# A change to a kernel

A Trainium2 kernel in raw Bass. Each change is traced through the code before it is run; then its result is given, and at the end why.

## The inputs

From the reference program:

~~~python
kernel_name = 'mk_decoder_postln_d2_seqx_r8_e5da28'
~~~

The reference program's inputs, by name, type and shape:

~~~text
x: float32 [4, 512, 128]
ctx_1024: float32 [4, 154, 128]
mask_BxS2_ik1: int32 [4, 154]
L0_attn_qkv_weight: float32 [384, 128]
L0_attn_qkv_weight_mask: float32 [384, 128]
L0_attn_out_weight: float32 [128, 128]
L0_attn_out_weight_mask: float32 [128, 128]
L0_attn_out_bias: float32 [128]
L0_attn_out_bias_mask: float32 [128]
L0_xattn_ln1_g: float32 [128]
L0_xattn_ln1_b: float32 [128]
L0_xattn_ln2_g: float32 [128]
L0_xattn_ln2_b: float32 [128]
L0_xattn_Wq: float32 [128, 1024]
L0_xattn_Wkv: float32 [128, 2048]
L0_xattn_Wo: float32 [1024, 128]
L0_ffn_router_w: float32 [16, 128]
L0_ffn_router_bias: float32 [16]
L0_ffn_up_proj: float32 [16, 128, 64]
L0_ffn_gate_proj: float32 [16, 128, 64]
L0_ffn_down_proj: float32 [16, 64, 128]
L0_ffn_sh_gate: float32 [128, 128]
L0_ffn_sh_up: float32 [128, 128]
L0_ffn_sh_down: float32 [128, 128]
L1_attn_Wq: float32 [128, 1024]
L1_attn_Wk: float32 [128, 1024]
L1_attn_Wv: float32 [128, 1024]
L1_attn_Wbeta: float32 [128, 16]
L1_attn_b_beta: float32 [16]
L1_attn_Wout: float32 [1024, 128]
L1_xattn_Wx: float32 [128, 128]
L1_xattn_bx: float32 [128]
L1_xattn_Wy: float32 [128, 128]
L1_xattn_by: float32 [128]
L1_xattn_Wv: float32 [128, 128]
L1_xattn_bv: float32 [128]
L1_ffn_Wr: float32 [8, 128]
L1_ffn_W1: float32 [8, 128, 512]
L1_ffn_b1: float32 [8, 512]
L1_ffn_Wo: float32 [512, 128]
L1_ffn_bo: float32 [128]
L1_ffn_gamma: float32 [128]
L1_ffn_beta: float32 [128]
~~~

## The kernel

This version passes the check below. Parts that the changes do not touch are left out, as marked.

~~~python
from contextlib import ExitStack
import numpy as np
import concourse.bass as bass
from concourse import mybir
F32 = mybir.dt.float32
F16 = mybir.dt.float16
I32 = mybir.dt.int32
U32 = mybir.dt.uint32
ALU = mybir.AluOpType
ACT = mybir.ActivationFunctionType
AX = mybir.AxisListType.X
NB, T, D, TC = 4, 512, 128, 154
NK = TC + T
SEL = 1024.0
NT = NB * T // 128
SB0 = 16512
ARENA0 = SB0 + 4 * 4992
MAGIC = 0x5F3759DF
SHARED = {
# ... lines 20 to 25 stand in the diff
}
def weave(*streams):
    live = [[g, n, 0] for g, n in streams]
    while live:
        s = min(live, key=lambda s: (s[2] + 1) / s[1])
        s[2] += 1
        if next(s[0], StopIteration) is StopIteration:
            live.remove(s)
def part(gen, n):
    for _ in range(n):
        if next(gen, StopIteration) is StopIteration:
            return
        yield
def later(n, gen):
    for _ in range(n):
        yield
    yield from gen
def both(first, then):
    yield from first
    yield from then
def run(gen):
    for _ in gen:
        pass
def bc(a, n):
    return a.unsqueeze(2).broadcast_to([a.shape[0], a.shape[1], n])
class Lane:
    def __init__(self, e, sem, name):
        self.e, self.sem, self.name, self.n, self.passed = e, sem, name, 0, {}
    def wait_ge(self, name, value):
        if value > 0 and self.passed.get(name, 0) < value:
            self.passed[name] = value
            self.e.wait_ge(self.sem(name), value + SHARED.get(name, ("", 0))[1])
    def step(self):
        self.n += 1
        return self.sem(self.name), 1
    def wait_own(self):
        self.wait_ge(self.name, self.n)
class Ring:
    until, bank = {}, {}
    def __init__(self, size, base=0):
        self.size, self.base, self.at = size, base, 0
    def take(self, t, key, n, name, value):
        if self.at + n > self.size:
            self.at = 0
        b = self.base + self.at
        self.at = (self.at + n) % self.size
        for i in range(b, b + n):
            if i in self.until:
                t.wait_ge(*self.until[i])
            self.until[i] = (name, value)
        self.bank[key] = b
        return b
class Room:
    def __init__(self, nc, word):
        self.nc, self.word = nc, word
    def take(self, name, words, dt=F32, parts=128):
        n = words * (2 if dt == F16 else 1)
        t = self.nc.alloc_sbuf_tensor_at(name, [parts, n], dt, offset=ARENA0 + 4 * self.word, align_bytes=4)
        self.word += words
        assert self.word <= 48128, (name, self.word)
        return t[:]
def build(nc, io, phases=6):
    with ExitStack() as ctx:
        sems = {}
        def sem(name):
            name = SHARED.get(name, (name, 0))[0]
            if name not in sems:
                sems[name] = ctx.enter_context(nc.semaphore(name))
            return sems[name]
        PS = ctx.enter_context(nc.psum_tensor("ps", [128, 8, 512], F32))
        def at(name, shape, dt, word):
            return nc.alloc_sbuf_tensor_at(name, shape, dt, offset=SB0 + 4 * word)
        X = at("X", [128, NT, 128], F32, 0)
        XT = at("XT", [128, NB * T], F32, 2048)
        ident = at("ident", [128, 128], F32, 4096)
        ident16 = at("ident16", [128, 128], F16, 4224)
        ones = at("ones", [128, 128], F32, 4288)
        sq = at("sq", [128, 4, 128], F32, 4416)
        st = at("st", [128, 14, 4], F32, 4928)
        Ring.until, Ring.bank = {}, {}
        ring = Ring(6)
        bank = Ring.bank
        def xb(b):
            return X[:, 4 * b:4 * b + 4, :]
        def cols(b):
            return slice(T * b, T * b + T)
        def mm(e, out, lhsT, rhs, start=True, stop=True):
            return e.matmul(out, lhsT, rhs, start=start, stop=stop, skip_group_check=True)
        def copy(e, out, a):
            return e.activation(out, a, ACT.Copy)
        def stt(e, out, a, s, b, op0, op1):
            return e.scalar_tensor_tensor(out=out, in0=a, scalar=s, in1=b, op0=op0, op1=op1)
        def dma(e, name, out, in_):
            e.dma_start(out, in_).then_inc(sem(name), 16)
        def rsqrt_steps(v, x, y, a, b):
            e = v.e
            v.wait_own()
            e.tensor_scalar(a.bitcast(I32), x.bitcast(I32), 1, None, ALU.logical_shift_right).then_inc(*v.step())
            v.wait_own()
            e.tensor_scalar(y.bitcast(I32), a.bitcast(I32), -1.0, float(MAGIC), ALU.mult, ALU.add).then_inc(*v.step())
            for k in range(3):
                yield
                v.wait_own()
                e.tensor_tensor(a, y, y, ALU.mult).then_inc(*v.step())
                v.wait_own()
                stt(e, b, a, -0.5, x, ALU.mult, ALU.mult).then_inc(*v.step())
                yield
                v.wait_own()
                stt(e, y, b, 1.5, y, ALU.add, ALU.mult).then_inc(*v.step())
        def normalize(v, x, eps, done=None, out=None, k=0, fine=False):
            e = v.e
            out = x if out is None else out
            e.tensor_reduce(st[:, k, :], x, AX, ALU.add).then_inc(*v.step())
            v.wait_own()
            e.tensor_scalar(st[:, k + 1, :], st[:, k, :], 1.0 / D, None, ALU.mult).then_inc(*v.step())
            v.wait_own()
            e.tensor_tensor(out, x, bc(st[:, k + 1, :], D), ALU.subtract).then_inc(*v.step())
            yield
            v.wait_own()
            e.tensor_tensor(sq[:], out, out, ALU.mult).then_inc(*v.step())
            if fine:
                yield
            v.wait_own()
            e.tensor_reduce(st[:, k + 2, :], sq[:], AX, ALU.add).then_inc(*v.step())
            yield
            v.wait_own()
            e.tensor_scalar(st[:, k + 3, :], st[:, k + 2, :], 1.0 / D, eps, ALU.mult, ALU.add).then_inc(*v.step())
            for _ in rsqrt_steps(v, st[:, k + 3, :], st[:, k + 4, :], st[:, k + 5, :], st[:, k + 6, :]):
                if fine:
                    yield
            yield
            v.wait_own()
            last = e.tensor_tensor(out, out, bc(st[:, k + 4, :], D), ALU.mult)
            if done:
                last.then_inc(sem(done), 1)
            else:
                last.then_inc(*v.step())
        def transpose4(e, bk, src):
            for j in range(4):
                last = e.transpose(PS[:, bk, 128 * j:128 * j + 128], src[:, j, :], ident[:])
            return last
        def turn_tensor(t, s, b, banks=ring):
            bk = banks.take(t, ("turn", s, b), 1, "xt_" + s, b + 1)
            t.wait_ge("xr_" + s, b + 1)
            transpose4(t.e, bk, xb(b)).then_inc(sem("tp_" + s), 1)
        def turn_scalar(a, s, b):
            a.wait_ge("tp_" + s, b + 1)
            copy(a.e, XT[:, cols(b)], PS[:, bank["turn", s, b], :]).then_inc(sem("xt_" + s), 1)
        def add_vector(v, b, bk, done):
            v.e.tensor_tensor(xb(b), xb(b), PS[:, bk, :].rearrange("p (a b) -> p a b", a=4), ALU.add).then_inc(sem(done), 1)
        rA = Room(nc, 9352)
        a_oT = [rA.take(f"a_oT{k}", 512) for k in range(2)]
        a_oq = [rA.take(f"a_oq{k}", 512).rearrange("p (q n) -> p q n", q=4) for k in range(2)]
        a_wo, a_wom = rA.take("a_wo", 128), rA.take("a_wom", 128)
        a_bo, a_bom = rA.take("a_bo", 128), rA.take("a_bom", 128)
        a_w, a_wm = rA.take("a_w", 1152), rA.take("a_wm", 1152)
        a_cst = rA.take("a_cst", 4)
        a_HI = [rA.take(f"a_HI{k}", 256, F16) for k in range(2)]
        a_QS = [rA.take(f"a_QS{k}", 256, F16) for k in range(4)]
        a_KS = [rA.take(f"a_KS{k}", 256, F16) for k in range(4)]
        a_VA = [rA.take(f"a_VA{k}", 2048).rearrange("p (c h x) -> p c h x", c=4, h=16) for k in range(2)]
        a_E = [rA.take(f"a_E{k}", 2048).rearrange("p (h n) -> p h n", h=4) for k in range(4)]
        a_MX = [rA.take(f"a_MX{k}", 256, F16).rearrange("p (q n) -> p q n", q=4) for k in range(2)]
# ... lines 189 to 194 stand in the diff
        def a_load_sync(s):
            e = s.e
            dma(e, "ld_wm", a_wm, io["qkv_m"])
            dma(e, "ld_wm", a_w, io["qkv_w"])
            dma(e, "ld_xt0", XT[:, cols(0)], io["x_T"][:, cols(0)])
            dma(e, "ld_cst", a_cst, io["a_cst"])
            dma(e, "ld_id", ident[:], io["ident"])
            dma(e, "ld_cx", b_CX, io["ctx_tm"])
            dma(e, "ld_cx", b_ln, io["x_ln"])
            dma(e, "ld_x", X[:], io["x_tm"])
            for b in range(1, NB):
                dma(e, f"ld_xt{b}", XT[:, cols(b)], io["x_T"][:, cols(b)])
            for o, i in ((a_wo, "ow"), (a_wom, "om"), (a_bo[0:1], "ob"), (a_bom[0:1], "obm")):
                dma(e, "ld_w0", o, io[i])
        def a_load_vector(v):
            e = v.e
            gate = 1.5 * 2.0 ** -24
            e.memset(ones[:], 1.0)
            for x in a_MX:
                last = e.memset(x, 0.0)
            last.then_inc(sem("a_mz"), 1)
            v.wait_ge("ld_wm", 32)
            e.tensor_scalar(a_wm, a_wm, gate, None, ALU.is_gt).then_inc(*v.step())
            v.wait_own()
            e.tensor_tensor(a_w, a_w, a_wm, ALU.mult).then_inc(sem("a_gate"), 1)
            v.wait_ge("ld_id", 16)
            e.tensor_copy(ident16[:], ident[:]).then_inc(sem("id16"), 1)
        def a_load_out_vector(v):
            e = v.e
            gate = 1.5 * 2.0 ** -24
            v.wait_ge("ld_w0", 64)
            e.tensor_scalar(a_wom, a_wom, gate, None, ALU.is_gt)
            e.tensor_scalar(a_bom[0:1], a_bom[0:1], gate, None, ALU.is_gt).then_inc(*v.step())
            v.wait_own()
            e.tensor_tensor(a_wo, a_wo, a_wom, ALU.mult)
            e.tensor_tensor(a_bo[0:1], a_bo[0:1], a_bom[0:1], ALU.mult).then_inc(sem("a_gate"), 1)
        def a_clear_gpsimd(p):
            for i in range(2):
                p.wait_ge("a_vz", 2 * i)
# ... lines 234 to 239 stand in the diff
            t.wait_ge(f"ld_xt{b}", 16)
            bk = aux.take(t, ("aqk", G, k), 1, "a_st", 2 * G + k + 1)
            mm(t.e, PS[:, bk, :], a_w[:, 512 * k + 128 * g:512 * k + 128 * g + 128], XT[:, cols(b)]).then_inc(sem("a_qk"), 1)
        def a_project_scalar(a, G, k):
            a.wait_ge("ld_cst", 16)
            a.wait_ge("a_qk", 2 * G + k + 1)
            a.wait_ge("a_st", 2 * G + k - 1)
            if k == 0:
                last = copy(a.e, a_HI[k], PS[:, AUX, :])
            else:
                last = a.e.activation(a_HI[k], PS[:, AUX, :], ACT.Identity, bias=a_cst[:, 2:3])
            last.then_inc(sem("a_hi"), 1)
        def a_project_vector(v, G, k):
            out = (a_QS, a_KS)[k][G % 4]
            v.wait_ge("ld_cst", 16)
            v.wait_ge("a_hi", 2 * G + k + 1)
            v.wait_ge("a_sc", 8 * (G - 3))
            stt(v.e, out, a_HI[k], a_cst[:, k:k + 1], PS[:, AUX, :], ALU.mult, ALU.add).then_inc(sem("a_st"), 1)
        def a_values_tensor(t, b):
            bk = aux.take(t, ("av", b), 1, "a_v", b + 1)
            for c in range(4):
                last = mm(t.e, PS[:, bk, 128 * c:128 * c + 128], XT[:, T * b + 128 * c:T * b + 128 * c + 128], a_w[:, 1024:1152])
            last.then_inc(sem("a_vp"), 1)
        def a_values_scalar(a, b):
            a.wait_ge("a_vp", b + 1)
            a.wait_ge("a_vz", 2 * (b % 2) + 2)
            a.wait_ge("a_pv", 16 * (b - 1))
            copy(a.e, a_VA[b % 2][:, :, :, 0:8],
                 PS[:, AUX, :].rearrange("p (c h x) -> p c h x", c=4, h=16)).then_inc(sem("a_v"), 1)
        def a_max_tensor(t, G, s):
            hp, q, n = s // 4, s % 4, 8 * G + s
            bk = ring.take(t, ("amx", n), 2, "a_mx", n + 1)
            t.wait_ge("a_st", 2 * G + 2)
            for k in range(2):
                r = slice(32 * (2 * hp + k), 32 * (2 * hp + k) + 32)
                last = mm(t.e, PS[:, bk + k, :], a_QS[G % 4][r, 128 * q:128 * q + 128], a_KS[G % 4][r, :])
            last.then_inc(sem("a_mt"), 1)
        def a_max_vector(v, G, s):
            hp, q, n = s // 4, s % 4, 8 * G + s
            bk = bank["amx", n]
            v.wait_ge("a_mt", n + 1)
            v.wait_ge("a_mz", 1)
            v.wait_ge("a_mg", G - 1)
            out = a_MX[G % 2][:, q, :].rearrange("p (h r) -> p h r", h=4)[:, 2 * hp:2 * hp + 2, 0]
            v.e.tensor_reduce(out, PS[:, bk:bk + 2, :], AX, ALU.max).then_inc(sem("a_mx"), 1)
        def a_row_tensor(t, G):
            bk = aux.take(t, ("am", G), 1, "a_mrow", G + 1)
            t.wait_ge("id16", 1)
            t.wait_ge("a_mx", 8 * G + 8)
            for q in range(4):
                last = mm(t.e, PS[:, bk, 128 * q:128 * q + 128], a_MX[G % 2][:, q, :], ident16[:])
            last.then_inc(sem("a_mg"), 1)
        def a_row_scalar(a, G):
            a.wait_ge("a_mg", G + 1)
            a.wait_ge("a_q2", G - 1)
            copy(a.e, a_MR[G % 2], PS[:, AUX, :]).then_inc(sem("a_mrow"), 1)
        def a_row_gpsimd(p, G):
            p.wait_ge("a_vz", 4)
            p.wait_ge("a_mrow", G + 1)
            p.wait_ge("a_q2", G)
            p.e.tensor_tensor(a_QS[G % 4], a_QS[G % 4], a_MR[G % 2], ALU.add).then_inc(sem("a_q2"), 1)
        def a_score_tensor(t, G, s, banks):
            c, hp, n = s // 2, s % 2, 8 * G + s
            bk = banks.take(t, ("as", n), 2, "a_ex", n + 1)
            t.wait_ge("a_q2", G + 1)
            for k in range(2):
                r = slice(32 * (2 * hp + k), 32 * (2 * hp + k) + 32)
                last = mm(t.e, PS[:, bk + k, :], a_KS[G % 4][r, 128 * c:128 * c + 128], a_QS[G % 4][r, :])
            last.then_inc(sem("a_sc"), 1)
        def a_score_scalar(a, G, s):
            c, hp, n = s // 2, s % 2, 8 * G + s
            bk = bank["as", n]
            a.wait_ge("a_sc", n + 1)
            a.wait_ge("a_pv", 4 * (G - 1) + c + 1)
            a.e.activation(a_E[c][:, 2 * hp:2 * hp + 2, :], PS[:, bk:bk + 2, :], ACT.Exp, scale=float(D) ** -0.5).then_inc(sem("a_ex"), 1)
        def a_pv_tensor(t, G, c):
            b, g = G // 4, G % 4
            t.wait_ge("a_ex", 8 * G + 2 * c + 2)
            t.wait_ge("a_v", b + 1)
            if c == 0:
                t.wait_ge("a_oc", G)
            for k in range(4):
                last = mm(t.e, PS[32 * k:32 * k + 32, ACC, :], a_VA[b % 2][:, c, 4 * g + k, :], a_E[c][:, k, :],
                          start=(c == 0), stop=(c == 3))
            last.then_inc(sem("a_pv"), 1)
        def a_take_scalar(a, G):
            a.wait_ge("a_pv", 4 * G + 4)
            a.wait_ge("a_sl", G - 1)
            copy(a.e, a_O[G % 2], PS[:, ACC, :]).then_inc(sem("a_oc"), 1)
        def a_den_tensor(t, G):
            bk = aux.take(t, ("ad", G), 1, "a_on", G + 1)
            t.wait_ge("a_oc", G + 1)
            transpose4(t.e, bk, a_O[G % 2].rearrange("p (q n) -> p q n", q=4)).then_inc(sem("a_sl"), 1)
        def a_den_vector(v, G):
            b, g = G // 4, G % 4
            ps = PS[:, AUX, :].rearrange("p (q h x) -> p q h x", q=4, h=4)
            rc = a_rec[:, 16 * (G % 2):16 * (G % 2) + 16].rearrange("p (q h) -> p q h", q=4)
            v.wait_ge("a_sl", G + 1)
            v.e.reciprocal(rc, ps[:, :, :, 8]).then_inc(*v.step())
            v.wait_own()
            v.wait_ge("a_tt", b - 1)
# ... lines 341 to 372 stand in the diff
            for b in range(NB - 1):
                yield from a_out_tensor(t, b)
                yield from later(2, ())
                turn_tensor(t, "A", b, ring if b < 2 else ringP)
                if b == 0:
                    yield from b_keys_tensor(t, 1)
                yield from later(21 if b == 0 else 26, ())
        def a_side_scalar(a):
            for b in range(NB - 1):
                yield from a_out_scalar(a, b)
                yield from later(2, ())
                turn_scalar(a, "A", b)
                yield from later(26, ())
        def a_side_vector(v):
            for b in range(NB - 1):
                yield from a_out_vector(v, b)
                yield from later(2, ())
                if b == 0:
                    yield from b_keys_vector(v, 1)
                yield from later(21 if b == 0 else 26, ())
        def a_tensor(t):
            t.wait_ge("ld_id", 16)
            for k in range(2):
                a_project_tensor(t, 0, k)
            keys = b_keys_tensor(t, 0)
            side = a_side_tensor(t)
            for p in range(NG + 2):
                G = p - 2
                for s in range(8):
                    if p < NG:
                        a_max_tensor(t, p, s)
                    if G >= 0:
                        a_score_tensor(t, G, s, ring if p < NG else ringS)
                        if s % 2 and s > 1:
                            a_pv_tensor(t, G, s // 2 - 1)
                        if s == 1 and G:
                            a_pv_tensor(t, G - 1, 3)
                        if s == 5 and G:
                            a_den_tensor(t, G - 1)
                    if s in (0, 2) and p + 1 < NG:
                        a_project_tensor(t, p + 1, s // 2)
                    if s == 4 and 0 < p <= NG:
                        a_row_tensor(t, p - 1)
                    if s == 7 and p < NG and p % 4 == 0:
# ... lines 417 to 422 stand in the diff
                        b_slot_tensor(t, 8 * (p - NG) + s)
            a_pv_tensor(t, NG - 1, 3)
            a_den_tensor(t, NG - 1)
        def a_scalar(a):
            for k in range(2):
                a_project_scalar(a, 0, k)
            side = a_side_scalar(a)
            for p in range(NG + 2):
                G = p - 2
                for s in range(8):
                    if G >= 0:
                        a_score_scalar(a, G, s)
                        if s == 2 and G:
                            a_take_scalar(a, G - 1)
                    if s in (0, 2) and p + 1 < NG:
                        a_project_scalar(a, p + 1, s // 2)
                    if s == 4 and 0 < p <= NG:
                        a_row_scalar(a, p - 1)
                    if s == 7 and p < NG and p % 4 == 0:
                        a_values_scalar(a, p // 4)
                    if 8 * p + s >= 62:
                        next(side, None)
                    if p >= NG:
                        b_slot_scalar(a, 8 * (p - NG) + s)
            a_take_scalar(a, NG - 1)
        def a_vector(v):
            a_load_vector(v)
            keys = b_keys_vector(v, 0)
            for k in range(2):
                a_project_vector(v, 0, k)
            next(keys)
            side = a_side_vector(v)
            for p in range(NG + 2):
                G = p - 2
                for s in range(8):
                    if p < NG:
# ... lines 459 to 464 stand in the diff
                        a_project_vector(v, p + 1, s // 2)
                    if p == 1:
                        next(keys, None)
                    if p == NG - 1 and s == 7:
                        b_clear_vector(v)
                    if 8 * p + s >= 62:
                        next(side, None)
                    if p >= NG:
                        b_slot_vector(v, 8 * (p - NG) + s)
            a_den_vector(v, NG - 1)
        def a_gpsimd(p):
# ... lines 476 to 481 stand in the diff
        A_TAIL = 8
        def a_tail_tensor(t):
            yield from a_out_tensor(t, NB - 1)
            for _ in range(4):
                yield
            turn_tensor(t, "A", NB - 1, ringP)
        def a_tail_scalar(a):
            yield from a_out_scalar(a, NB - 1)
            for _ in range(4):
                yield
            turn_scalar(a, "A", NB - 1)
        def a_tail_vector(v):
            yield from a_out_vector(v, NB - 1)
            for _ in range(4):
                yield
        NKP = NK + 6
        NU = 4 * NB
        r0 = Room(nc, 0)
        b_wq, b_wk, b_wv = (r0.take(n, 1024) for n in ("b_wq", "b_wk", "b_wv"))
        b_wo = r0.take("b_wo", 1024).rearrange("p (a n) -> p a n", a=8)
        b_ln = r0.take("b_ln", 4)
        b_sel = r0.take("b_sel", 512, F16).rearrange("p (a n) -> p a n", a=8)
        c_sel = Room(nc, 47524).take("c_sel", 512, F16).rearrange("p (a n) -> p a n", a=8)
        r0 = Room(nc, 5124)
        b_KV = r0.take("b_KV", NB * NKP).rearrange("p (b n) -> p b n", b=NB)
        b_CX = r0.take("b_CX", 1024).rearrange("p (a n) -> p a n", a=8)
        b_LX = r0.take("b_LX", 512).rearrange("p (a n) -> p a n", a=4)
        rB = Room(nc, 9352)
        b_OT = [rB.take(f"b_OT{k}", 4096).rearrange("p (a n) -> p a n", a=8) for k in range(2)]
        b_X = [rB.take(f"b_X{k}", 1024).rearrange("p (c n) -> p c n", c=2) for k in range(2)]
        b_EH = [rB.take(f"b_EH{k}", 512, F16).rearrange("p (c n) -> p c n", c=2) for k in range(6)]
        b_EL = [rB.take(f"b_EL{k}", 512, F16).rearrange("p (c n) -> p c n", c=2) for k in range(6)]
        b_XR = rB.take("b_XR", 512)
        b_RH = [rB.take(f"b_RH{k}", 256, F16) for k in range(2)]
        b_RL = [rB.take(f"b_RL{k}", 256, F16) for k in range(2)]
        b_den = [rB.take(f"b_den{k}", 512) for k in range(2)]
        b_rd = rB.take("b_rd", 512)
        b_rp = rB.take("b_rp", 512, F16).rearrange("p (k n) -> p k n", k=2)
        b_one = rB.take("b_one", 64, F16).rearrange("p (g n) -> p g n", g=4)
        def b_four(name, words):
            return rB.take(name, words, F16).rearrange("p (t a n) -> p t a n", t=2, a=2)
        b_S11, b_S21 = b_four("b_S11", 2 * NKP), b_four("b_S21", 2 * NKP)
        assert rB.word <= 32160, rB.word
        rB = Room(nc, 32160)
        b_S1, b_S2 = [b_four("b_S10", 2 * NKP), b_S11], [b_four("b_S20", 2 * NKP), b_S21]
        b_M1, b_M2 = [b_four(f"b_M1{k}", 1024) for k in range(2)], [b_four(f"b_M2{k}", 1024) for k in range(2)]
        b_VH = [rB.take(f"b_VH{k}", 672, F16).rearrange("p (c n) -> p c n", n=64) for k in range(3)]
        b_VL = [rB.take(f"b_VL{k}", 672, F16).rearrange("p (c n) -> p c n", n=64) for k in range(3)]
        b_Hq = [rB.take(f"b_Hq{k}", 512, F16).rearrange("p (a n) -> p a n", a=2) for k in range(2)]
        b_Hk = [rB.take(f"b_Hk{k}", NKP, F16).rearrange("p (a n) -> p a n", a=2) for k in range(2)]
        b_Lq = rB.take("b_Lq", 512, F16).rearrange("p (a n) -> p a n", a=2)
        b_Lk = rB.take("b_Lk", NKP, F16).rearrange("p (a n) -> p a n", a=2)
        b_mx = rB.take("b_mx", 32).rearrange("p (c q h) -> p c q h", c=2, q=4)
        b_mm = rB.take("b_mm", 8, F16).rearrange("p (q h) -> p q h", q=4)
        b_mrow = rB.take("b_mrow", 256, F16)
        assert rB.word <= 47524, rB.word
        ringS, ringM, ringP = Ring(2, 0), Ring(2, 2), Ring(2, 4)
        def b_load_sync(s):
            for o, i in ((b_wq, "x_wq"), (b_wk, "x_wk"), (b_wv, "x_wv"), (b_wo, "x_wo"), (b_sel, "b_sel"), (c_sel[0:48], "c_sel")):
                dma(s.e, "ld_w1", o, io[i])
        B_KEYS = (("c", 0), ("l", 0), ("l", 1), ("c", 1), ("l", 2), ("l", 3))
        B_KEYS_OF = (2, 3, 5, 6)
        def b_keys_tensor(t, k, banks=ring):
            kind, i = B_KEYS[k]
            for _ in range(5):
                yield
            bk = banks.take(t, ("bkv", k), 1, "b_kv", k + 1)
            t.wait_ge("b_ln", k + 1)
            transpose4(t.e, bk, b_LX if kind == "l" else b_CX[:, 4 * i:4 * i + 4, :]).then_inc(sem("b_kt"), 1)
        def b_keys_vector(v, k):
            e = v.e
            kind, i = B_KEYS[k]
            v.wait_ge("ld_cx", 32)
            if kind == "l":
                v.wait_ge("xr_A", i + 1)
                v.wait_ge("b_kt", k)
                yield from normalize(v, xb(i), 1e-5, "b_ln", b_LX)
            else:
                yield from normalize(v, b_CX[:, 4 * i:4 * i + 4, :], 1e-5, "b_ln")
# ... lines 561 to 564 left out
            if kind == "l":
                e.tensor_scalar(b_KV[:, i, TC:NK], PS[:, bk, :], b_ln[:, 2:3], b_ln[:, 3:4], ALU.mult, ALU.add).then_inc(sem("b_kv"), 1)
            else:
                for j in range(2):
                    last = e.tensor_scalar(b_KV[:, 2 * i + j, 0:TC], PS[:, bk, 256 * j:256 * j + TC], b_ln[:, 0:1], b_ln[:, 1:2],
                                           ALU.mult, ALU.add)
# ... lines 571 to 616 left out
        def b_project_scalar(a, u, k):
# ... lines 618 to 620 left out
            if k < 6:
                a.wait_ge(f"b_w{i}", 64 * (u // 2))
                a.wait_ge("b_mt", 16 * (u - 1))
                if k < 2:
                    last = copy(e, b_Hq[i][:, k, :], PS[:, bk, :])
                else:
                    h = 333 * (k % 2)
                    last = copy(e, b_Hk[i][:, (k - 2) // 2, h:h + 333], PS[:, bk, 0:333])
            else:
# ... lines 630 to 632 left out
                last = copy(e, b_VH[u % 3][:, c:c + w // 64, :], PS[:, bk, 0:w].rearrange("p (c n) -> p c n", n=64))
# ... lines 634 to 698 left out
        def b_row_scalar(a, u):
            a.wait_ge("b_mg", u + 1)
            a.wait_ge("b_mw", 16 * u)
            copy(a.e, b_mrow[0:4], PS[0:4, bank["br", u], :]).then_inc(sem("b_mrow"), 1)
        def b_row_sync(s, u):
# ... lines 704 to 707 left out
            dma(s.e, "b_mr", b_M2[u % 2][64:65].rearrange("p t a n -> p (t a) n"), io["s_xm"].unsqueeze(0))
# ... lines 709 to 724 left out
        def b_score_scalar(a, u, s):
# ... lines 726 to 728 left out
            if s < 10:
# ... lines 730 to 737 left out
                copy(a.e, b_EH[k % 6], b_X[k % 2]).then_inc(sem("b_eh"), 1)
            else:
# ... lines 740 to 743 left out
                copy(a.e, b_RH[u % 2], b_XR).then_inc(sem("b_eh"), 1)
# ... lines 745 to 752 left out
        def b_pv_tensor(t, u, s):
# ... lines 754 to 756 left out
            if u == 0:
                t.wait_ge("a_add", 4)
# ... lines 759 to 773 left out
        def b_take_scalar(a, u, k):
# ... lines 775 to 778 left out
            copy(a.e, b_OT[b % 2][:, 2 * g + k, :], PS[:, 6 + k, :]).then_inc(sem("b_oc"), 1)
# ... lines 780 to 795 left out
        def b_den_vector(v, u, c):
# ... lines 797 to 801 left out
            else:
                last = v.e.tensor_tensor(b_den[b % 2], b_den[b % 2], PS[:, bk, :], ALU.add)
            last.then_inc(sem("b_dn"), 1)
        def b_out_tensor(t, b, banks=ringP):
# ... lines 806 to 808 left out
            for a in range(8):
                bk = banks.take(t, ("bsel", b, a), 1, "b_sel", 8 * b + a + 1)
                t.wait_ge("b_rt", b + 1)
                mm(e, PS[:, bk, :], b_sel[:, a, :], b_rp[:, 0, :], stop=False)
                mm(e, PS[:, bk, :], b_sel[:, a, :], b_rp[:, 1, :], start=False).then_inc(sem("b_st"), 1)
                yield
            yield
            bo = banks.take(t, ("bo", b), 1, "b_add", b + 1)
# ... lines 817 to 824 left out
        def b_out_vector(v, b):
# ... lines 826 to 832 left out
            e.tensor_tensor(b_rp[:, 1, :], b_rd, b_rp[:, 0, :], ALU.subtract).then_inc(sem("b_rt"), 1)
# ... lines 834 to 836 left out
            for a in range(8):
                v.wait_ge("b_st", 8 * b + a + 1)
# ... lines 839 to 844 left out
            add_vector(v, b, bank["bo", b], "b_add")
            yield
            v.wait_ge("b_add", b + 1)
            yield from normalize(v, xb(b), 1e-5, "xr_B")
# ... lines 849 to 968 left out
        def b_tail_tensor(t):
            yield from b_out_tensor(t, NB - 1, ring)
# ... lines 971 to 1021 left out
        def c_route_tensor(t, b):
# ... lines 1023 to 1025 left out
            bk = ring.take(t, ("clg", b), 1, "c_lg", b + 1)
            for j in range(4):
                o = PS[:, bk, 16 * j:16 * j + 16]
                mm(e, o, XT[:, T * b + 128 * j:T * b + 128 * j + 128], c_rw, stop=False)
                last = mm(e, o, ones[0:1, :], c_rb[0:1], start=False)
            last.then_inc(sem("c_lt"), 1)
            yield
            bk = ring.take(t, ("cct", b), 1, "c_ct", b + 1)
# ... lines 1034 to 1041 left out
        def c_route_vector(v, b):
            e, i = v.e, b % 2
            iob = iota.unsqueeze(1).broadcast_to([128, 4, 16])
# ... lines 1045 to 1050 left out
            e.tensor_scalar(c_wt[:, 0, :], c_wt[:, 1, :], 1.0, None, ALU.add).then_inc(*v.step())
# ... lines 1052 to 1064 left out
            e.tensor_tensor(c_oh[:, 2], c_oh[:, 0], c_oh[:, 1], ALU.add).then_inc(sem("c_oh"), 1)
# ... lines 1066 to 1079 left out
        def c_experts_tensor(t, b):
            e = t.e
            route = c_route_tensor(t, b + 1) if b + 1 < NB else iter(())
            for p in range(9):
# ... lines 1084 to 1088 left out
                bu = ring.take(t, ("cgu", b, p), 2, name, value)
# ... lines 1090 to 1128 left out
        def c_down_tensor(t, b):
            e, H = t.e, c_H[b % 2]
            bo = ring.take(t, ("cd", b), 1, "c_add", b + 1)
# ... lines 1132 to 1138 left out
        def c_down_vector(v, b):
# ... lines 1140 to 1142 left out
            add_vector(v, b, bank["cd", b], "c_add")
            v.wait_ge("c_add", b + 1)
            yield from normalize(v, xb(b), 1e-5, "xr_C", fine=b == NB - 1)
# ... lines 1146 to 1204 left out
        def d_keys_tensor(t, m, banks):
# ... lines 1206 to 1209 left out
            if m % 2 == 0:
                bk = banks.take(t, ("dbt", b), 1, "d_bt", b + 1)
                for c in range(4):
                    o = PS[:, bk, 16 * c:16 * c + 16]
                    mm(e, o, XT[:, T * b + 128 * c:T * b + 128 * c + 128], d_wb, stop=False)
                    last = mm(e, o, ones[0:1, :], d_bb[0:1], start=False)
                last.then_inc(sem("d_btm"), 1)
            for c in range(4):
                n = 4 * m + c
                bk = banks.take(t, ("dk", n), 1, "d_sq", n + 1)
# ... lines 1220 to 1223 left out
            for p in range(5):
                if p < 4:
                    n = 4 * m + p
                    bk = banks.take(t, ("dkt", n), 1, "d_kt", n + 1)
# ... lines 1228 to 1231 left out
                if p in (2, 4):
                    j, n = p // 2 - 1, 2 * m + p // 2 - 1
                    bk = [banks.take(t, ("dg", n, par), 1, "d_g", 2 * n + par + 1) for par in range(2)]
# ... lines 1235 to 1241 left out
        def d_keys_scalar(a, m):
# ... lines 1243 to 1253 left out
            for c in range(4):
# ... lines 1255 to 1257 left out
                copy(e, KV[:, c, 1].rearrange("p h n -> p (h n)"), ps)
# ... lines 1259 to 1263 left out
            for p in range(5):
                if p < 4:
# ... lines 1266 to 1269 left out
                    copy(e, KT[:, p, :], PS[:, bank["dkt", n], :]).then_inc(sem("d_kt"), 1)
                yield
        def d_keys_vector(v, m):
# ... lines 1273 to 1276 left out
            for c in range(4):
                n = 4 * m + c
                v.wait_ge("d_sq", n + 1)
                e.tensor_reduce(d_z[:, i, 0, 8 * c:8 * c + 8], d_sqk[n % 2].rearrange("p (h n) -> p h n", h=8), AX,
                                ALU.add).then_inc(sem("d_ss"), 1)
# ... lines 1282 to 1301 left out
            for p in range(5):
                if p in (2, 4):
# ... lines 1304 to 1306 left out
                    for par in range(2):
                        o = 16 * (n % 2) + 8 * par
                        e.tensor_tensor(L[:, o:o + 8, :], PS[:, bank["dg", n, par], :].rearrange("p (i n) -> p i n", i=8),
                                        d_ml.unsqueeze(1).broadcast_to([128, 8, 64]), ALU.mult).then_inc(sem("d_g"), 1)
                yield
        def d_blocks_scalar(a, m):
            a.wait_ge("d_g", 4 * m + 4)
            for q in (0, 2):
                L = d_L[m % 2][BLK[q]]
                last = copy(a.e, L[:, :, 32:64], L[:, :, 0:32])
# ... lines 1317 to 1326 left out
        def d_rows_scalar(a, m):
            a.wait_ge("d_xt", m + 1)
            for q in (0, 2):
                x = d_XB[BLK[q]]
                last = copy(a.e, x[:, :, 0:32], x[:, :, 32:64])
# ... lines 1332 to 1354 left out
        def d_inverse_gpsimd(p, m):
# ... lines 1356 to 1358 left out
            for t in range(31, 0, -1):
                n = 32 - t
                tm = d_tmp[:, 0:t * n].rearrange("p (s t) -> p s t", s=t)
                a = d_G[:, t, 0:t].unsqueeze(2).broadcast_to([128, t, n])
                x = d_XI[:, t, t:32].unsqueeze(1).broadcast_to([128, t, n])
# ... lines 1364 to 1471 left out
        def d_prep_scalar(a, u):
            e, j = a.e, u % 2
            X = d_XE[u % 2]
            def turned(p):
                a.wait_ge("d_qm", 2 * u + p + 1)
                copy(e, d_QT[j][:, p, :], PS[:, bank["dq", u, p], :]).then_inc(sem("d_qt"), 1)
# ... lines 1478 to 1493 left out
            for half in range(2):
                r = BLK[2 * half]
                last = copy(e, X[r, :, 32:64], PS[r, bank["dm", u], :].rearrange("p (i n) -> p i n", i=16))
# ... lines 1497 to 1499 left out
            for k in range(4):
                a.wait_ge("d_um", 4 * u + k + 1)
                copy(e, d_UW[j][:, 4 * k:4 * k + 4, :],
# ... lines 1503 to 1507 left out
            for half in range(2):
                n = 4 - half
                copy(e, d_S[j][:, 1 + half:8:2].rearrange("p c a n -> p c (a n)"),
# ... lines 1511 to 1516 left out
            for half in range(2):
                copy(e, out[:, :, :, half, :],
                     PS[:, bank["do", u, half], :].rearrange("p (a c n) -> p a c n", a=2, c=4)).then_inc(sem("d_o"), 1)
            yield
        def d_prep_vector(v, u):
# ... lines 1522 to 1546 left out
            for par in range(2):
                e.tensor_tensor(d_PT[j][:, 8 * par:8 * par + 8, :], PS[:, bank["dp", u, par], :].rearrange("p (i n) -> p i n", i=8),
                                d_mu.unsqueeze(1).broadcast_to([128, 8, 64]), ALU.mult).then_inc(sem("d_pt"), 1)
# ... lines 1550 to 1554 left out
            for half in range(2):
                o = 1 - half
                ps = PS[:, bank["da", u, half], 128 * o:128 * o + 384]
                for a in range(2):
                    last = e.tensor_tensor(A[:, o:o + 3, half, 64 * a:64 * a + 64], d_id.unsqueeze(1).broadcast_to([128, 3, 64]),
# ... lines 1560 to 1608 left out
        def d_chain_vector(v, u):
# ... lines 1610 to 1612 left out
            for cc in range(1, 8):
                n = 6 * u + cc - 1
                if cc < 7:
# ... lines 1616 to 1618 left out
                    e.tensor_tensor(s, s, PS[:, 6, o:o + 128], ALU.add).then_inc(sem("d_s"), 1)
                if cc % 4 == 3:
# ... lines 1621 to 1623 left out
                    e.tensor_tensor(x, x, PS[:, 5, :].rearrange("p (a n) -> p a n", a=2)[:, :, w:256],
                                    ALU.add).then_inc(sem("d_ot"), 1)
# ... lines 1626 to 1628 left out
            if u % 4 == 3:
# ... lines 1630 to 1633 left out
                add_vector(v, b, 7, "d_add")
# ... lines 1635 to 1642 left out
        def d_late_vector(v, b):
            v.wait_ge("d_add", b + 1)
            yield from normalize(v, xb(b), 1e-5, "xr_D", fine=True)
# ... lines 1646 to 1678 left out
        e_mk = Room(nc, rE.word).take("e_mk", NB * TC)
# ... lines 1680 to 1682 left out
        assert rE.word <= 13604, rE.word
# ... lines 1684 to 1713 left out
        def e_first_tensor(t):
# ... lines 1715 to 1720 left out
            for k in range(2):
                bk = ringD.take(t, ("emk", k), 1, "e_mk", k + 1)
                mm(e, PS[:, bk, 0:308], ones[0:1, :], e_mrf[0:1, 308 * k:308 * k + 308]).then_inc(sem("e_mb"), 1)
            for b in range(NB):
                yield
                bk = ringD.take(t, ("ev", b), 1, "e_vp", b + 1)
                for c in range(2):
# ... lines 1728 to 1730 left out
                    last = mm(e, o, ones[0:1, 0:n], e_bv[0:1], start=False)
                last.then_inc(sem("e_vm"), 1)
        def e_first_vector(v):
# ... lines 1734 to 1738 left out
            for k in range(2):
                v.wait_ge("e_km", k + 1)
                e.tensor_scalar(e_Kp[:, 308 * k:308 * k + 308], PS[:, bank["ek", k], 0:308], e_bxy[:, 1:2], None,
                                ALU.add).then_inc(sem("e_kp"), 1)
# ... lines 1743 to 1792 left out
        def e_attend_scalar(a, b):
# ... lines 1794 to 1803 left out
            for c in range(2):
                n = E_SIZE[c]
                last = copy(a.e, e_ET[i][0:n, c, :], PS[0:n, bank["ex", b] + c, :])
# ... lines 1807 to 1811 left out
        def e_attend_vector(v, b):
# ... lines 1813 to 1815 left out
            e.tensor_scalar(e_Qp[i], PS[:, bank["eq", b], :], e_bxy[:, 0:1], None, ALU.add).then_inc(sem("e_q"), 1)
            yield
            bk, S = bank["es", b], e_S[i]
            mk = e_mk[:, TC * b:TC * b + TC].unsqueeze(1).broadcast_to([128, 2, TC])
            v.wait_ge("e_sm", b + 1)
            v.wait_ge("e_mk", 2)
            for a in range(2):
                last = e.tensor_tensor(S[:, 2 * a:2 * a + 2], PS[:, bk + a, 0:2 * TC].rearrange("p (q n) -> p q n", q=2), mk, ALU.add)
# ... lines 1824 to 1838 left out
            for j in range(4):
                last = stt(e, X[:, 4 * b + j, :], PS[:, bk + j // 2, 129 * (j % 2):129 * (j % 2) + 128], e_rd[:, j:j + 1],
                           X[:, 4 * b + j, :], ALU.mult, ALU.add)
            last.then_inc(sem("e_add"), 1)
            v.wait_ge("e_add", b + 1)
            yield from normalize(v, xb(b), 1e-5, "xr_E", k=7)
# ... lines 1845 to 1853 left out
        f_gam = rF.take("f_gam", 256)
# ... lines 1855 to 1880 left out
        def f_start_tensor(t):
# ... lines 1882 to 1884 left out
            bk = ring.take(t, "fgam", 1, "f_gam", 1)
            mm(t.e, PS[:, bk, 0:256], ones[0:1, :], f_gb[0:1]).then_inc(sem("f_gm"), 1)
        def f_start_vector(v):
# ... lines 1888 to 1891 left out
            e.memset(f_M16[1][0:64], 0.0).then_inc(sem("f_bz"), 1)
            v.wait_ge("f_bz", 1)
# ... lines 1894 to 1896 left out
            stt(e, f_B16[32:40], f_b1[0:8], F_UP, f_B16[0:8], ALU.mult, ALU.subtract).then_inc(sem("f_bz"), 1)
            v.wait_ge("f_gm", 1)
            e.tensor_copy(f_gam, PS[:, bank["fgam"], 0:256]).then_inc(sem("f_gam"), 1)
        def f_route_tensor(t, b):
            e = t.e
            bk = ring.take(t, ("flg", b), 1, "f_lg", b + 1)
# ... lines 1903 to 1907 left out
            bk = ring.take(t, ("fct", b), 1, "f_m", b + 1)
# ... lines 1909 to 1912 left out
            for k in range(8):
# ... lines 1914 to 1916 left out
                bk = ring.take(t, ("fbc", n), 1, "f_mk", n + 1)
                t.wait_ge("f_m", b + 1)
                mm(e, PS[:, bk, :], f_sel[0:8, k, :], f_M16[b % 2][0:8]).then_inc(sem("f_bm"), 1)
        def f_route_scalar(a, b):
# ... lines 1921 to 1924 left out
            copy(e, f_XHL[:, 0], XT[:, cols(b)]).then_inc(sem("f_xh"), 1)
            yield
            for k in range(8):
# ... lines 1928 to 1932 left out
                copy(e, f_mk[n % 3], PS[:, bank["fbc", n], :]).then_inc(sem("f_mk"), 1)
        def f_route_vector(v, b):
            e, i = v.e, b % 2
            iob = f_iota[:, 0:8].unsqueeze(1).broadcast_to([128, 4, 8])
# ... lines 1937 to 1947 left out
            v.wait_ge("f_bz", 1)
# ... lines 1949 to 1953 left out
            for k in range(8):
# ... lines 1955 to 1958 left out
                e.tensor_tensor(f_XM[i][:, k], f_XHL, f_mk[n % 3].unsqueeze(1).broadcast_to([128, 2, 512]),
                                ALU.mult).then_inc(sem("f_xm"), 1)
        def f_hidden_tensor(t, b):
# ... lines 1962 to 1964 left out
            t.wait_ge("f_bz", 2)
# ... lines 1966 to 1977 left out
            bk = ring.take(t, ("fo", b), 1, "f_y", b + 1)
            t.wait_ge("f_h", 4 * b + 4)
            for j in range(4):
# ... lines 1981 to 1983 left out
                last = mm(e, o, ones[0:1, :], f_bo[0:1], start=False)
# ... lines 1985 to 1994 left out
        def f_hidden_vector(v, b):
            e, Y = v.e, f_Y[b % 2]
            g3 = f_gam[:, 0:128].unsqueeze(1).broadcast_to([128, 4, 128])
            b3 = f_gam[:, 128:256].unsqueeze(1).broadcast_to([128, 4, 128])
# ... lines 1999 to 2002 left out
            e.tensor_tensor(Y, xb(b), PS[:, bank["fo", b], :].rearrange("p (a b) -> p a b", a=4), ALU.add).then_inc(sem("f_y"), 1)
# ... lines 2004 to 2006 left out
            v.wait_ge("f_gam", 1)
            e.tensor_tensor(Y, Y, g3, ALU.mult).then_inc(*v.step())
            v.wait_own()
            e.tensor_tensor(Y, Y, b3, ALU.add).then_inc(*v.step())
            v.wait_own()
            v.wait_ge("xt_E", b + 1)
            e.tensor_tensor(xb(b), xb(b), Y, ALU.add).then_inc(*v.step())
            v.wait_own()
            run(normalize(v, xb(b), 1e-5, "xr_F"))
# ... lines 2016 to 2027 left out
        def f_late_vector(v, b):
            yield from normalize(v, xb(b), 1e-5, "xr_D", k=7)
# ... lines 2030 to 2041 left out
        def store_sync(s, stage):
            for b in range(NB):
                s.wait_ge("xr_" + stage, b + 1)
                dma(s.e, "store", io["out"][:, 4 * b:4 * b + 4, :], xb(b))
# ... lines 2046 to 2050 left out
        def _(e):
# ... lines 2052 to 2057 left out
            c_order(t, c_route_tensor, c_experts_tensor, b_tail_tensor(t), d_keys_tensor(t, 0, ring), d_keys_tensor(t, 1, ring),
# ... lines 2059 to 2211 left out
~~~

## The check

Each version is built for the chip and then run in the instruction-level simulator with its race detector on. The run must end, and the outputs must be finite and agree with the reference within bounds. A version can fail by a data race, a semaphore race, a deadlock, NaN or inf, wrong values, a read of memory that it has not written, or a refusal by the build. The simulator fills memory that was never written with NaN and refuses most reads of bytes that still belong to an earlier tile. The race detector takes semaphore waits and drains, with what follows from them, as order. Queue order serves between TensorE's matmuls and transposes, except in the row-tile case below; on another engine it does not order a compute instruction's write after an earlier compute instruction's read, whatever the distance. It also counts as data races, when nothing orders them, two engines on one PSUM bank and 32-partition quadrant, reads included; two matmuls from different row tiles of one tiling mode into one bank and quadrant; and two Pool instructions in which different Q7 cores both read or both write the same 16 partitions, the cores being counted from each operand's start partition. A wait on an engine's compute instruction covers its earlier compute instructions. Most reads of SBUF or PSUM bytes last written under another tensor's name are refused, padding included.

## Change 1, to the kernel above

~~~diff
--- before.py
+++ after.py
@@ -20,6 +20,7 @@
     "e_km": ("a_qk", 32), "e_kp": ("a_hi", 32), "e_vm": ("a_st", 32), "e_vp": ("a_vp", 4), "e_qm": ("a_v", 4),
     "e_q": ("a_mt", 128), "e_sm": ("a_mx", 128), "e_ms": ("a_mg", 16), "e_ng": ("a_mrow", 16), "e_mk": ("a_q2", 16),
     "e_et": ("a_sc", 128), "e_xt": ("a_ex", 128), "e_x": ("a_ot", 4), "e_pv": ("a_tt", 4), "e_add": ("a_gate", 2), "e_mf": ("b_ln", 6), "e_mb": ("b_mm", 16),
+    "f_gm": ("b_rt", 4), "f_gam": ("b_add", 4), "f_bz": ("b_st", 32),
     "f_lt": ("a_mz", 1), "f_lg": ("a_vz", 4), "f_oh": ("a_out", 4), "f_ctp": ("a_add", 4), "f_m": ("a_on", 16),
     "f_bm": ("a_oc", 16), "f_xm": ("a_pv", 64),
     "d_x1": ("b_kv", 6), "d_btm": ("b_kt", 6), "xr_E": ("xr_A", 4), "tp_E": ("tp_A", 4), "xt_E": ("xt_A", 4), "xr_F": ("xr_B", 4),
@@ -189,6 +190,8 @@
         a_MR = [rA.take(f"a_MR{k}", 256, F16) for k in range(2)]
         a_O = [rA.take(f"a_O{k}", 512) for k in range(2)]
         a_rec = rA.take("a_rec", 32)
+        a_bb = rA.take("a_bb", 128)
+        assert rA.word <= 32160, rA.word
         ACC, AUX = 7, 6
         aux = Ring(1, 6)
         NG = 4 * NB
@@ -234,6 +237,17 @@
                 p.e.memset(a_VA[i], 0.0).then_inc(sem("a_vz"), 1)
                 p.wait_ge("a_vz", 2 * i + 1)
                 p.e.memset(a_VA[i][:, :, :, 8:9], 1.0).then_inc(sem("a_vz"), 1)
+        def a_bias_tensor(t):
+            bk = aux.take(t, "abb", 1, "a_bb", 1)
+            t.wait_ge("a_gate", 2)
+            mm(t.e, PS[:, bk, 0:128], ones[0:1, :], a_bo[0:1]).then_inc(sem("a_bm"), 1)
+        def a_bias_vector(v):
+            v.wait_ge("a_bm", 1)
+            v.e.tensor_copy(a_bb, PS[:, AUX, 0:128]).then_inc(sem("a_bb"), 1)
+        def a_bias_gpsimd(p, b):
+            p.wait_ge("ld_x", 16)
+            p.wait_ge("a_bb", 1)
+            p.e.tensor_tensor(xb(b), xb(b), a_bb.unsqueeze(1).broadcast_to([128, 4, 128]), ALU.add).then_inc(sem("a_xb"), 1)
         def a_project_tensor(t, G, k):
             b, g = G // 4, G % 4
             t.wait_ge("a_gate", 1)
@@ -341,32 +355,30 @@
             out = a_oq[b % 2].rearrange("p q (h x) -> p q h x", x=8)[:, :, 4 * g:4 * g + 4, :]
             v.e.tensor_tensor(out, ps[:, :, :, 0:8], rc.unsqueeze(3).broadcast_to([128, 4, 4, 8]), ALU.mult).then_inc(sem("a_on"), 1)
         def a_out_tensor(t, b):
-            e = t.e
-            bk = aux.take(t, ("at", b), 1, "a_ot", b + 1)
+            e, banks = t.e, ring if b < NB - 1 else aux
+            bk = banks.take(t, ("at", b), 1, "a_ot", b + 1)
             t.wait_ge("a_on", 4 * b + 4)
             transpose4(e, bk, a_oq[b % 2]).then_inc(sem("a_tt"), 1)
             yield
-            bk = aux.take(t, ("ao", b), 1, "a_add", b + 1)
+            bk = banks.take(t, ("ao", b), 1, "a_add", b + 1)
             t.wait_ge("a_gate", 2)
             t.wait_ge("a_ot", b + 1)
             for j in range(4):
-                o = PS[:, bk, 128 * j:128 * j + 128]
-                mm(e, o, a_oT[b % 2][:, 128 * j:128 * j + 128], a_wo, stop=False)
-                last = mm(e, o, ones[0:1, :], a_bo[0:1], start=False)
+                last = mm(e, PS[:, bk, 128 * j:128 * j + 128], a_oT[b % 2][:, 128 * j:128 * j + 128], a_wo)
             last.then_inc(sem("a_out"), 1)
             for _ in range(3):
                 yield
         def a_out_scalar(a, b):
             a.wait_ge("a_tt", b + 1)
             a.wait_ge("a_out", b - 1)
-            copy(a.e, a_oT[b % 2], PS[:, AUX, :]).then_inc(sem("a_ot"), 1)
+            copy(a.e, a_oT[b % 2], PS[:, bank["at", b], :]).then_inc(sem("a_ot"), 1)
             for _ in range(4):
                 yield
         def a_out_vector(v, b):
             yield
             v.wait_ge("a_out", b + 1)
-            v.wait_ge("ld_x", 16)
-            add_vector(v, b, AUX, "a_add")
+            v.wait_ge("a_xb", b + 1)
+            add_vector(v, b, bank["ao", b], "a_add")
             v.wait_ge("a_add", b + 1)
             yield from normalize(v, xb(b), 1e-5, "xr_A")
         def a_side_tensor(t):
@@ -417,6 +429,8 @@
                         a_values_tensor(t, p // 4)
                     if p == 1:
                         next(keys, None)
+                    if p == 2 and s == 1:
+                        a_bias_tensor(t)
                     if 8 * p + s >= 62:
                         next(side, None)
                     if p >= NG:
@@ -459,6 +473,8 @@
                         a_max_vector(v, p, s)
                     if p == 1 and s == 7:
                         a_load_out_vector(v)
+                    if p == 2 and s == 1:
+                        a_bias_vector(v)
                     if s == 6 and G > 0:
                         a_den_vector(v, G - 1)
                     if s in (1, 3) and p + 1 < NG:
@@ -476,6 +492,8 @@
             a_clear_gpsimd(p)
             for G in range(NG):
                 a_row_gpsimd(p, G)
+                if G % 4 == 2:
+                    a_bias_gpsimd(p, G // 4)
         def a_sync(s):
             a_load_sync(s)
             b_load_sync(s)
~~~

### Trace

1. The diff, hunk by hunk.
 - SHARED: `f_gm`, `f_gam`, `f_bz` move onto `b_rt`, `b_add`, `b_st` with offsets 4, 4, 32.
 - Room rA: `a_bb`, 128 words, and an assert at 32160.
 - New `a_bias_tensor` (aux bank 6, semaphore `a_bm`), `a_bias_vector` (reads bank 6, writes `a_bb`, semaphore `a_bb`), `a_bias_gpsimd` (adds `a_bb` to `xb(b)`, semaphore `a_xb`).
 - `a_out_tensor`: ring instead of aux for b < 3, bias matmuls gone. `a_out_scalar` and `a_out_vector` look up the bank; vector waits `a_xb` instead of `ld_x`.
 - `a_tensor`: `a_bias_tensor` at p == 2, s == 1. `a_vector`: `a_bias_vector` at p == 2, s == 1. `a_gpsimd`: bias after rows G = 2, 6, 10, 14.

2. SHARED offsets. `b_rt` gets one increment per b in its printed line, 4 in all. `b_add` gets one per b, 4. `b_st` gets 8 per b, 32. Vector waits for `b_st` 32 itself before it could issue the F-phase increments, and tensor is both the waiter on `b_rt` and the producer of `f_gm`. The first `f_bz` wait becomes 33 and the last 34. None of the three targets appears elsewhere in the six SHARED lines shown as context. The offsets agree with the counts.

3. Space. rA from 9352: oT 1024 gives 10376, oq 1024 gives 11400, wo/wom/bo/bom 512 gives 11912, w/wm 2304 gives 14216, cst 4 gives 14220, HI 512 gives 14732, QS and KS 2048 gives 16780, VA 4096 gives 20876, E 8192 gives 29068, MX 512 gives 29580, MR 512 gives 30092, O 1024 gives 31116, rec 32 gives 31148, bb 128 gives 31276. The limit 32160 leaves 884 words, 3536 bytes. The assert holds.

4. Does `a_bb` (31148 to 31276) collide with B? rB up to `b_one` ends at 29384; `b_S11` ends at 30728 and `b_S21` at 32072, so `a_bb` lies in `b_S21`, beside `a_O` and `a_rec`. The writers of `b_S21` are left out. The last read of `a_bb` is the gpsimd add after row 14, and the `a_q2` increment of row 15 follows it on the same engine, so a wait that rests on G = 15 scores covers it. Nothing printed breaks this.

5. Operands of the bias chain. `ones` is written by a vector memset before the `a_gate` increments; `a_bo[0:1]` is gated by the instruction that makes `a_gate` 2, issued at p == 1, s == 7. The matmul writes 128 fp32 columns of one bank. The gpsimd add touches SBUF only, which respects the Trainium skill's rule in "PSUM — Partial Sum Buffer" that GpSimd cannot reach PSUM. `ld_x` 16 orders the load of X before it. The operands are legal.

6. When does tensor issue the bias matmul, and what does its bank need? `aux = Ring(1, 6)` has one slot, bank 6. At p = 2, s = 0 tensor runs `a_project_tensor(t, 3, 0)`, whose take is `aux.take(t, ("aqk", G, k), 1, "a_st", 2 * G + k + 1)`, so `until[6]` becomes ("a_st", 7). At s = 1 it runs `a_max_tensor(2, 1)` and `a_score_tensor(0, 1)`, both on `ring`, banks 0 to 5. G is 0, so no pv or den call, and the side generator starts only at 8p+s >= 62. Then `a_bias_tensor` calls `aux.take(t, "abb", 1, "a_bb", 1)`, which executes `t.wait_ge("a_st", 7)`. Could that wait be dropped as already passed? The highest earlier wait on `a_st` is from `a_max_tensor` at G = 2, value 6, or the take of project(3, 0), which waited on the previous owner of the bank. That owner was `a_row_tensor(0)` at p = 1, s = 4, naming `a_mrow` 1. So 7 is a new value and the wait is emitted.

7. Who raises `a_st` to 7? The only printed increment is in `a_project_vector`. G = 0 gives 1 and 2 before the loop; p = 0 gives 3 and 4; p = 1 gives 5 and 6; the seventh is `a_project_vector(v, 3, 0)` at p = 2, s = 1. The alias `e_vm` on `a_st` belongs to phase E and cannot help.

8. Where does it stand on vector relative to the bias copy? In the vector loop at p = 2, s = 1 the order is: `a_max_vector(v, p, s)`, then `if p == 2 and s == 1: a_bias_vector(v)`, then `if s == 6 and G > 0`, then `if s in (1, 3) and p + 1 < NG:` with `a_project_vector(v, p + 1, s // 2)`. So vector meets `v.wait_ge("a_bm", 1)` before it issues the instruction that makes `a_st` 7. The only increment of `a_bm` sits on the bias matmul, behind tensor's wait for `a_st` 7.

9. Is there a way out of the circle? The calls are direct, not woven generators, and each engine runs its own instruction stream with a blocking wait in it. The scalar engine's part, `a_hi` 7 for project(3, 0), can complete, but the stt that consumes it is on vector behind `a_bm`. Tensor can pass `a_gate` 2, and its max step (2, 1) precedes the bias, so vector does reach the `a_bm` wait. Neither side can proceed: tensor holds at `a_st` >= 7, vector at `a_bm` >= 1, on every schedule.

10. Remaining places. In `a_out_tensor`, the ring takes for b < 3 record `a_ot` and `a_add`, and the scalar and vector readers use `bank["at", b]` and `bank["ao", b]`, set at build time by the tensor stream. The order in which the engines' programs are generated is left out, though existing lookups such as `bank["amx", n]` already need tensor first. The dropped bias matmul is replaced by the gpsimd add, ordered by `a_xb` before `add_vector`. The gpsimd bias after row 2 also needs `a_bb` 1. No earlier race or bad read is visible before p = 2.

11. Weighing: the space, aliases and operands close. The cyclic wait at p = 2, s = 1 is certain and comes early, long before the B and F phases. The forecast is a deadlock between tensor waiting for the PSUM bank 6 release and vector waiting for the bias matmul.

Verdict before the run: it deadlocks (chance of passing: 3 in 100).

### Result

The version deadlocked.

~~~text
DeadlockException: Deadlock detected!
simulate(): machine quiescent with 15 timeline(s) still parked — deadlock:
  Core 0: PE waits for DVE, DVE waits for PE.
  Core 0: PE is stuck at I-357 (EventSemaphore, just before kernel.py:114): a_st (Sem104) is 6 and must be >= 7. DVE I-16685 (TensorScalarPtr, kernel.py:118) would add 1, but comes 1 instruction after I-16683, where DVE is stuck; 29 more instructions would add to it.
~~~

## Trying a fix

Step 8 found it: PE waits for `a_st` 7 while it is 6, and DVE, stuck at I-16683, is one instruction before I-16685, the increment. The repair must issue `a_project_vector(v, 3, 0)` before `a_bias_vector(v)`, matching tensor's order of use of bank 6.

~~~diff
--- before.py
+++ after.py
@@ -474,10 +474,10 @@
                     if p == 1 and s == 7:
                         a_load_out_vector(v)
-                    if p == 2 and s == 1:
-                        a_bias_vector(v)
                     if s == 6 and G > 0:
                         a_den_vector(v, G - 1)
                     if s in (1, 3) and p + 1 < NG:
                         a_project_vector(v, p + 1, s // 2)
+                    if p == 2 and s == 1:
+                        a_bias_vector(v)
                     if p == 1:
                         next(keys, None)
~~~

Vector now raises `a_st` to 7 before it waits for `a_bm`, and `a_bb` 1 still comes before `a_project_vector(v, 3, 1)` at s == 3, which tensor's next take of bank 6 needs. No count or space total changes. What may have been hidden lies later: the new ring takes from slot 62 on, the reuse of `a_bb` by `b_S21`, and the aliases of phase F, whose left-out lines carry the remaining risk. Chance of passing: 84 in 100.

The patched version passed the check.

The run confirms that issuing the G = 3, k = 0 projection before the bias copy ends the cycle, and that the later ring takes, the aliases and the reuse of `a_bb` pass the check; the patched version was not run on a chip. The patch cures the fault by reordering two calls on DVE. It adds no wait and gives up no part of the change. Taking a `ring` bank for the bias, with its lookup in `a_bias_vector`, is another place to mend, not run, so the order in the patch is one repair and "must" in the try is too strict.

## Why change 1 failed

The rule comes from the code: a wait blocks everything later on its engine, so the engine that releases a bank's previous owner has to issue that release ahead of its own wait for the next owner's result. Before the change the bias matmuls sat inside `a_out_tensor`, in the same bank take as the output product, so the bias was not an owner of bank 6 on its own. A chip would hang too (not run); the Trainium skill's "Debugging Trainium Hangs" lists unsatisfiable semaphore waits as a cause.

The trace in hindsight. The forecast was right, by the real cause. Steps 6 to 8 decided it, and they hold. Step 4 rested on left-out writers of `b_S21`, and step 10 on the left-out order of program generation. The failing run was built and simulated, so the `bank` lookups found their keys. The patched version keeps the new `a_bb` at words 31148 to 31276, the aliases and the ring banks, so the check accepts them; whether they hold on a chip is not run. The trace named no second fault, and the passing run shows none.

To carry over. When a new step takes a slot of a PSUM ring, look up which engine's instruction releases the slot's previous owner, and check that this release is issued before that engine waits for the new step's result or for anything that rests on it.
